# Gated cross-attention followed by a top-2 mixture of eight experts

A Trainium2 kernel in raw Bass, and a series of changes to it. Each change is traced through the code, then its result is given.

The kernel walks 16 blocks of 128 tokens through normalisation, masked cross-attention and a gated residual, then routes every token to two of eight experts. Sync moves blocks and weights, GpSimd splits weights and gathers rows, ScalarE evaluates activations, VectorE does statistics and routing, and TensorE does the matmuls. VectorE weaves routing steps from a `side` list between the attention steps of each pass; `cum` and `tab` on TensorE turn ranks into a table of token numbers in PSUM, kept in `Tsb`. Nine full expert tiles from the first `EB` = 4 batches are started early, the rest are listed when all batches are routed, and up to 39 tiles run through the expert loop. Explicit semaphores order all engines, with rotating slots for `X`, `XG`, `YT` and the weight loads.

## The inputs

The reference program's inputs, by name, type and shape:

~~~text
x: float32 [8, 256, 512]
ctx_2048: float32 [8, 256, 512]
mask_BxS2_bk0: bool [8, 256]
g_xattn: float32 [1]
g_ffn: float32 [1]
L0_ffn_w_router: float32 [8, 512]
L0_ffn_w_gate: float32 [8, 192, 512]
L0_ffn_w_up: float32 [8, 192, 512]
L0_ffn_w_down: float32 [8, 512, 192]
~~~

## The kernel

This version passes the check below. Parts that the changes do not touch are left out, as marked.

~~~python
import concourse.bass as bass
from concourse import mybir
from concourse.alu_op_type import AluOpType as ALU
from contextlib import ExitStack, nullcontext
B, S, D = 8, 256, 512
T = B * S
E, I = 8, 192
NTK = 16
NT = 39
NTP = 40
NF = 2 * T // 128
KC = 4
DW = 520
NB = 5
ROWS = T + 128 * NB
NU = 5 * E
NST = 8
SPLIT = [0, 1, 1, 3, 2, 3, 3, 2, 3, 3, 2, 3, 3, 3, 2, 3, 3]
EB = 4
NE = 4 * EB - 7
NEP = (NE + 3) // 4 * 4
NL = 32
NXT = 7
EPS = 1e-5
RB = 6
SIDES = [(2, 2, 5), (2, 2, 3), (1, 1, 2), (1, 1, 2), (2, 2, 2), (2, 2, 3), (1, 3, 4), (2, 1, 2)] + [(0, 0, 0)] * 31
AHEAD = 12
SCALE = float(D) ** -0.5
def flamingo(nc, x, ctxn, ctxt, mask, gates, wr, wgu, wd1, wd2, cst, cstb, out):
    fp32 = mybir.dt.float32
    f32r = mybir.dt.float32r
    bf16 = mybir.dt.bfloat16
    i32 = mybir.dt.int32
    u32 = mybir.dt.uint32
    ACT = mybir.ActivationFunctionType
    AX = mybir.AxisListType
    x2s = nc.dram_tensor("x2s", [T, DW], fp32, kind="Internal").ap()
    ctx = ExitStack()
    with ctx:
        def sb(name, shape, dt=fp32, where=None):
            return (where or ctx).enter_context(nc.sbuf_tensor(name, shape, dt))
        def pb(name):
            return ctx.enter_context(nc.psum_tensor(name, [128, 512], fp32))
        def sem(name):
            return ctx.enter_context(nc.semaphore(name))
# ... lines 46 to 52 left out
        CS = sb("CS", [128, 525])
# ... lines 54 to 68 left out
        CB = sb("CB", [128, 272], bf16)
# ... lines 70 to 73 left out
        WR = sb("WR", [128, KC, E])
# ... lines 75 to 84 left out
        GB = sb("GB", [128, 10])
# ... lines 86 to 88 left out
        MS = sb("MS", [128, 8, 2, E], bf16)
        ERE = sb("ERE", [1, NEP], i32)
        ERL = sb("ERL", [1, NL], i32)
        IXE = sb("IXE", [128, NEP], i32)
        IXI = sb("IXI", [128, NL], i32)
        IXG = sb("IXG", [128, NL], i32)
        TF = sb("TF", [1, 30])
        TW = sb("TW", [1, 30])
        TE = sb("TE", [1, NE - 1])
        TV = sb("TV", [1, NE - 1])
        TNE = sb("TNE", [1, 1], i32)
        TN = sb("TN", [1, 2], i32)
        LN = sb("LN", [1, 1], i32)
# ... lines 102 to 104 left out
        WS = sb("WS", [128, 2, 512])
        TA = sb("TA", [128, 4, 128], f32r)
        TB = sb("TB", [128, 4, 128], f32r)
# ... lines 108 to 119 left out
        OH = sb("OH", [128, 2, 2, E])
# ... lines 121 to 138 left out
        EJ = sb("EJ", [128, NTP, E])
# ... lines 140 to 142 left out
        X = sb("X", [128, NXT, D], where=a)
        CT = sb("CT", [128, 2, KC, S], where=a)
        CX = sb("CX", [128, 2, 2, D], where=a)
        XL = sb("XL", [128, D], where=a)
        XLT = sb("XLT", [128, 2, KC, 128], where=a)
        P = sb("P", [128, 2, S], where=a)
        PT = sb("PT", [128, 2, 2, 128], where=a)
# ... lines 150 to 152 left out
        NX = 6
        XG = sb("XG", [128, NX, DW], where=b_)
# ... lines 155 to 157 left out
        SG = sb("SG", [128, 2, I], where=b_)
        H = sb("H", [128, 2, 256], where=b_)
# ... lines 160 to 162 left out
        YT = sb("YT", [128, NB, D], where=b_)
        b_.close()
        A0, A1, S0, S1, PO, PL, PC, PTB = [pb(n) for n in ("A0", "A1", "S0", "S1", "PO", "PL", "PC", "PTB")]
        SC = [S0, S1]
        def xg(j):
            return (j + 2) % NX
        s_c = sem("s_c")
# ... lines 170 to 251 left out
        def part(u):
            return u // 5, (u % 5 if u < NU - 5 else (u - 1) % 5)
        def wunit(u):
            e, n = part(u)
            if n < 3:
                c = slice(1536 * e + 512 * n, 1536 * e + 512 * n + 512)
                return wgu[3 * e + n], WGlf[:, c].bitcast(fp32), WGhf[:, c], WGlf[:, c]
            if n == 4:
                return wd2[e], WS[:, e % 2, :], WD2[:, e, :], WD2[64:128, e, :]
            return wd1[e], WD1l[:, e, :].bitcast(fp32), WD1h[:, e, :], WD1l[:, e, :]
        def units(s):
            return range(*[min(NU, sum(SPLIT[:max(0, n)])) for n in (s, s + 1)])
        STEPS = NTK + 9
        def tiles_of(eng):
            eng.wait_ge(s_ln, 1)
            return eng.value_load(LN[0:1, 0:1], min_val=NF, max_val=NT)
        def lives(eng, n, j):
            return eng.If(n > j) if j >= NF else nullcontext()
        @block.sync
        def _(sp):
            def loadx(k):
                if k >= NXT:
                    sp.wait_ge(s_so[k % NXT], 16 * (k // NXT))
                    sp.wait_ge(s_y2, k - NXT + 1)
                sp.dma_start(X[:, k % NXT, :], x[k // 2][:, k % 2, :]).then_inc(s_x[k % NXT], 16)
            def loadct(b):
                if b >= 2:
                    sp.wait_ge(s_sc, 2 * (b - 1))
                sp.dma_start(CT[:, b % 2, :, :], ctxt[b]).then_inc(s_ct[b % 2], 16)
            def loadcx(b):
                if b >= 2:
                    sp.wait_ge(s_pv, 2 * (b - 1))
                sp.dma_start(CX[:, b % 2, :, :], ctxn[b]).then_inc(s_cx[b % 2], 16)
            def rows(to, k):
                return to[k // 2 * S:(k // 2 + 1) * S, :].rearrange("(p i) d -> p i d", i=2)[:, k % 2, :]
            def loadw(u):
                if u >= NST:
                    sp.wait_ge(s_wh, u - NST + 1)
                if part(u)[1] == 4 and u >= 10:
                    sp.wait_ge(s_wl, 5 * part(u)[0] - 5)
                sp.dma_start(wunit(u)[1], wunit(u)[0]).then_inc(s_ws[u % NST], 16)
            loadx(0)
            sp.dma_start(CS[:, :], cst).then_inc(s_c, 16)
            sp.dma_start(mrow[:], mask).then_inc(s_m, 16)
            sp.dma_start(gr[:, :], gates).then_inc(s_m, 16)
            sp.dma_start(CB[:, :], cstb).then_inc(s_cb2, 16)
            loadx(1)
            loadct(0)
            loadcx(0)
            loadx(2)
            sp.dma_start(WR[:, :, :], wr).then_inc(s_cb2, 16)
            loadx(3)
            loadct(1)
# ... lines 305 to 309 left out
            for s in range(STEPS + 2):
# ... lines 311 to 319 left out
                if 0 <= k < NTK:
                    sp.wait_ge(s_y2, k + 1)
                    sp.dma_start(rows(x2s, k)[:, 0:D], Y2[:, k % 2, :]).then_inc(s_sy[k % 2], 16)
                k = s - 3
                if 0 <= k < NTK:
                    sp.wait_ge(s_x2, k + 1)
                    sp.dma_start(rows(out, k), X[:, k % NXT, :]).then_inc(s_so[k % NXT], 16)
                if s >= 9 and s % 2 == 1 and (s - 9) // 2 < B:
                    b = (s - 9) // 2
                    sp.wait_ge(s_cb, b + 1)
                    sp.dma_start(x2s[b * S:(b + 1) * S, D:DW].rearrange("(p i) d -> p i d", i=2),
                                 comb[:, 2 * b:2 * b + 2, :]).then_inc(s_scb[b >= EB], 16)
            live = tiles_of(sp)
            for i in range(NB):
                sp.wait_ge(s_add[i], 16 * ((NF + NB - 1 - i) // NB))
            for j in range(NF, NT):
                with lives(sp, live, j):
                    sp.wait_ge(s_add[j % NB], 16 * (j // NB + 1))
            for j in range(NT - NX, NT):
                with lives(sp, live, j - NX):
                    sp.wait_ge(s_g[j % NX], 16 * (j // NX + 1))
        @block.gpsimd
        def _(pool):
            pool.wait_ge(s_c, 16)
            last = [None]
            def settle():
                if last[0]:
                    pool.wait_ge(*last[0])
# ... lines 348 to 351 left out
            def lo(u):
                pool.wait_ge(s_wh, u + 1)
                _, raw, hi, low = wunit(u)
                half = part(u)[1] == 4
                p = slice(64, 128) if half else slice(0, 128)
                if half:
                    settle()
                pool.tensor_tensor(out=low, in0=raw[p], in1=hi[p].bitcast(fp32), op=ALU.subtract).then_inc(s_wl, 1)
                last[0] = (s_wl, u + 1)
                if half:
                    settle()
            def odds(b):
                pool.wait_ge(s_dd, b + 1)
                pool.wait_ge(s_cb, b)
                pool.tensor_tensor(out=e2[:, :, 0], in0=euler.to_broadcast([128, 2]), in1=dd[:, :, 0], op=ALU.pow)\
                    .then_inc(s_e2, 1)
            def gather(j):
                if j >= NX:
                    pool.wait_ge(s_tx, j - NX + 1)
                    pool.wait_ge(s_cj, j - NX + 1)
                rows, at = (x2s[0:EB * S, :], IXE[:, j:j + 1]) if j < NE else (x2s, IXG[:, j - NE:j - NE + 1])
                pool.indirect_dma_start(out=XG[:, xg(j), :], out_offset=None, in_=rows,
                                        in_offset=bass.IndirectOffsetOnAxis(ap=at, axis=0))\
                    .then_inc(s_g[j % NX], 16)
            def landed(n):
                for i in range(NB):
                    if (n + NB - 1 - i) // NB:
                        pool.wait_ge(s_add[i], 16 * ((n + NB - 1 - i) // NB))
            def stored(*tiles):
                pool.wait_ge(s_y2, max(tiles) + 1)
                for k in tiles:
                    pool.wait_ge(s_so[k % NXT], 16 * (k // NXT + 1))
            def fence(j):
                bits, i = (early, j - 1) if j < NE else (turns[(j - NE - 1) // 15], (j - NE - 1) % 15)
                with pool.If((bits & (1 << i)) != 0):
                    landed(j)
            rstd(mv1, 0, rs1, s_st1, s_rs1)
            rstd(mv1, 1, rs1, s_st1, s_rs1)
            for s in range(NTK + 3):
                for u in units(s - 1)[0:1]:
                    lo(u)
                if 0 <= s - 3 < NTK:
                    rstd(mv2, s - 3, rs2, s_st2, s_rs2)
                if s == NTK + 2:
# ... lines 396 to 402 left out
                if s == NTK:
                    pool.wait_ge(s_ixe, 1)
                    pool.wait_ge(s_sy[0], 16 * EB)
                    pool.wait_ge(s_sy[1], 16 * EB)
                    pool.wait_ge(s_scb[0], 16 * EB)
                    stored(9, 10)
                    gather(0)
# ... lines 410 to 420 left out
            for j in range(NT):
                with lives(pool, live, j):
# ... lines 423 to 433 left out
                    if j + NX == NE:
                        pool.wait_ge(s_ixg, 1)
                        pool.wait_ge(s_sy[0], 16 * 8)
                        pool.wait_ge(s_sy[1], 16 * 8)
                        pool.wait_ge(s_scb[1], 16 * (B - EB))
                    if j + NX < NT:
                        gather(j + NX)
# ... lines 441 to 447 left out
        def _(act):
# ... lines 449 to 480 left out
            def x2ln(k):
                act.wait_ge(s_nb2, k + 1)
                if k >= 2:
                    act.wait_ge(s_t2, k - 1)
                    act.wait_ge(s_sy[k % 2], 16 * (k // 2))
                act.activation(Y2[:, k % 2, :], X[:, k % NXT, :], ACT.Identity, bias=nb2[:, k:k + 1],
                               scale=rs2[:, k:k + 1]).then_inc(s_y2, 1)
            def hi(u):
                act.wait_ge(s_ws[u % NST], 16 * (u // NST + 1))
                act.activation(wunit(u)[2], wunit(u)[1], ACT.Copy).then_inc(s_wh, 1)
            def weigh(b):
                act.wait_ge(s_dd, b + 1)
# ... lines 493 to 506 left out
            def hhi(j):
                act.wait_ge(s_th, j + 1)
                if j >= 2:
                    act.wait_ge(s_dn, j - 1)
                act.activation(HTh[:, j % 2, :, :], SC[j % 2][:, 0:256].rearrange("p (k c) -> p k c", k=2),
                               ACT.Copy).then_inc(s_hh, 1)
            def yev(j):
                act.wait_ge(s_dn, j + 1)
                act.wait_ge(s_cj, j + 1)
                if j >= NB:
                    act.wait_ge(s_add[j % NB], 16 * (j // NB))
                act.activation(YT[:, j % NB, :], PO[:, :], ACT.Copy, scale=cj[:, j % 4:j % 4 + 1])\
                    .then_inc(s_y, 1)
# ... lines 520 to 542 left out
            x2ln(14)
            live = None
            for j in range(NT):
                with lives(act, live, j):
                    silu(j)
                    if j < 2:
                        ev2(14 + j)
                    if j == AHEAD:
                        live = tiles_of(act)
                    if j + 1 < NT:
                        xhi(j + 1)
                    if j == 0:
                        x2ln(15)
                    if j >= 1:
                        yev(j - 1)
                    hhi(j)
                    if j == 7:
                        act.wait_ge(s_ejp, 1)
                        act.wait_ge(s_er, 1)
                        act.activation(EJ[:, NE:NT, :],
                                       PL[:, 64:64 + (NT - NE) * E].rearrange("p (j e) -> p j e", e=E), ACT.Copy,
                                       scale=GB[:, 8:9]).then_inc(s_ej, 1)
            for j in range(NF, NT + 1):
                with act.If(live == j):
                    yev(j - 1)
        @block.vector
        def _(dve):
            chain = [0]
            def link(ins):
                chain[0] += 1
                ins.then_inc(s_d, 1)
# ... lines 574 to 583 left out
            def need(n):
                dve.wait_ge(s_d, n)
            def stats(src, mv, k, s_out):
# ... lines 587 to 591 left out
                need(n)
                dve.tensor_scalar(mv[:, k, 1:2], mv[:, k, 1:2], EPS, None, ALU.add).then_inc(s_out, 1)
                yield
            def st1(k):
                dve.wait_ge(s_x[k % NXT], 16 * (k // NXT + 1))
                yield from stats(X[:, k % NXT, :], mv1, k, s_st1)
            def nbias(mv, rs, nb, k, s_in, s_out):
                dve.wait_ge(s_in, k + 1)
                dve.tensor_scalar(nb[:, k:k + 1], mv[:, k, 0:1], rs[:, k:k + 1], -1.0, ALU.mult, ALU.mult)\
                    .then_inc(s_out, 1)
                yield
            def rowmax(k):
# ... lines 604 to 606 left out
                need(n)
                dve.tensor_scalar(nmx[:, k:k + 1], nmx[:, k:k + 1], -SCALE, None, ALU.mult).then_inc(s_mx, 1)
                yield
            done = {}
            def norm(k):
                if k == 0:
                    dve.wait_ge(s_gb, 1)
                    dve.tensor_copy(GB[:, :], PC[:, 0:10]).then_inc(s_gbc, 1)
                    dve.wait_ge(s_gbc, 1)
                dve.wait_ge(s_ex, k + 1)
# ... lines 617 to 621 left out
                yield
            def x2(k):
                need(done[k])
                dve.wait_ge(s_pv, k + 1)
                xt = X[:, k % NXT, :]
                dve.scalar_tensor_tensor(out=xt, in0=PO[:, :], scalar=rinv[:, k:k + 1], in1=xt,
                                         op0=ALU.mult, op1=ALU.add).then_inc(s_x2, 1)
                yield
                dve.wait_ge(s_x2, k + 1)
                yield from stats(xt, mv2, k, s_st2)
            def top2(b):
                dve.wait_ge(s_rt, 2 * b + 2)
                for i in range(2):
                    n = mark(dve.max(out=mx[:, i, :], in_=PL[:, 8 * i:8 * i + 8]))
                    yield
                need(n)
                for i in range(2):
                    last = dve.max_index(out=ix[:, i, :], in_max=mx[:, i, :], in_values=PL[:, 8 * i:8 * i + 8])
                    if i == 0:
                        yield
                last.then_inc(s_lc, 1)
                yield
                if b:
                    dve.wait_ge(s_e2, b)
                dve.tensor_tensor(dd[:, :, :], mx[:, :, 1:2], mx[:, :, 0:1], ALU.subtract).then_inc(s_dd, 1)
                yield
            def ranks(b):
                dve.wait_ge(s_lc, b + 1)
                n = mark(dve.tensor_tensor(OH[:, :, :, :], io8,
                                           ix[:, :, 0:2].unsqueeze(3).to_broadcast([128, 2, 2, E]), ALU.is_equal))
                yield
                need(n)
                dve.tensor_tensor(MS[:, b, :, :], OH[:, :, 0, :], OH[:, :, 1, :], ALU.add).then_inc(s_ms, 1)
                yield
                if b >= RB:
                    return
                dve.wait_ge(s_ms, b + 1)
                dve.wait_ge(s_rn, b + 1)
                n = mark(dve.tensor_tensor(Rt[:, :], Rn[:, b, :], MS[:, b, 0, :], ALU.add))
                yield
                need(n)
                dve.tensor_tensor(Rn[:, b + 1, :], Rt[:, :], MS[:, b, 1, :], ALU.add).then_inc(s_rn, 1)
                yield
            def slots(b):
                dve.wait_ge(s_cum, b + 1)
                dve.tensor_tensor(pr[:, :, :, :], OH[:, :, :, :],
                                  PC[:, 0:16].rearrange("p (i e) -> p i e", i=2).unsqueeze(2)
                                  .to_broadcast([128, 2, 2, E]), ALU.mult).then_inc(s_cr, 1)
                yield
                dve.wait_ge(s_cr, b + 1)
                n = mark(dve.reduce_sum(sl[:, :, :], pr[:, :, :, :], AX.X))
                yield
                need(n)
                n = mark(dve.tensor_scalar(Qi[:, :, :], sl[:, :, :], 1.0 / 128, -0.49609375, ALU.mult, ALU.add))
                yield
                need(n)
                n = mark(dve.scalar_tensor_tensor(out=rr[:, :, :], in0=Qi[:, :, :], scalar=-128.0, in1=sl[:, :, :],
                                                  op0=ALU.mult, op1=ALU.add))
                yield
                if b:
                    dve.wait_ge(s_tab, b)
                dve.tensor_tensor(TA[:, :, :], io128.unsqueeze(1).to_broadcast([128, 4, 128]),
                                  Qi[:, :, :].rearrange("p i k -> p (i k)").unsqueeze(2).to_broadcast([128, 4, 128]),
                                  ALU.is_equal)
                yield
                need(n)
                for i in range(2):
                    for k in range(2):
                        dve.tensor_scalar(TB[:, 2 * i + k, :], io128, rr[:, i, k:k + 1],
                                          tv[:, 2 * b + i:2 * b + i + 1], ALU.is_equal, ALU.mult).then_inc(s_oh, 1)
                        yield
            def coefs(b):
                dve.wait_ge(s_e2, b + 1)
                n = mark(dve.tensor_scalar(den[:, :, :], e2[:, :, :], 1.0, None, ALU.add))
                yield
                need(n)
                n = mark(dve.reciprocal(cc[:, :, 0:1], den[:, :, :]))
                yield
                need(n)
                n = mark(dve.tensor_tensor(cc[:, :, 1:2], cc[:, :, 0:1], e2[:, :, :], ALU.mult))
                yield
                need(n)
                n = mark(dve.tensor_tensor(pc[:, :, :, :], OH[:, :, :, :],
                                           cc[:, :, :].unsqueeze(3).to_broadcast([128, 2, 2, E]), ALU.mult))
                yield
                need(n)
                dve.tensor_tensor(comb[:, 2 * b:2 * b + 2, :], pc[:, :, 0, :], pc[:, :, 1, :], ALU.add)\
                    .then_inc(s_cb, 1)
                yield
            def chosen(turn, counts, half, lqx, n):
                dve.tensor_scalar(nti[:, :], counts, 1.0 / 128, half, ALU.mult, ALU.add).then_inc(s_nti, 1)
                yield
                dve.wait_ge(s_nti, turn)
                n0 = mark(dve.tensor_copy(ntf[:, :], nti[:, :]))
                yield
                need(n0)
                n0 = mark(dve.tensor_tensor(pn[:, :, :], lte, ntf[:, :].unsqueeze(1).to_broadcast([128, 2, E]),
                                            ALU.mult))
                yield
                need(n0)
                n0 = mark(dve.reduce_sum(sv[:, :], pn[:, :, :], AX.X))
                yield
                need(n0)
                n0 = mark(dve.tensor_scalar(bad[:, :], sv[:, 1:2], lq, 1000.0, ALU.is_le, ALU.mult))
                yield
                need(n0)
                n0 = mark(dve.scalar_tensor_tensor(out=jq[:, :], in0=sv[:, 0:1], scalar=lqx, in1=bad[:, :],
                                                   op0=ALU.add, op1=ALU.add))
                yield
                need(n0)
                n0 = mark(dve.tensor_scalar(sel[:, 0:n], io40[:, 0:n], jq[:, 0:1], None, ALU.is_equal))
                yield
                need(n0)
                dve.tensor_tensor(selE[:, 0:n, :], sel[:, 0:n].unsqueeze(2).to_broadcast([128, n, E]),
                                  eq8.unsqueeze(1).to_broadcast([128, n, E]), ALU.mult).then_inc(s_sel, 1)
                yield
            def braid(p, q):
                for _ in p:
                    next(q, None)
                    yield
                yield from q
            def queue(*parts):
                for p in parts:
                    yield from p
            side = []
            def weave(main, every):
                def step():
                    while side:
                        if next(side[0], side) is not side:
                            return
                        side.pop(0)
                wait = 0
                for _ in main:
                    for _ in range(wait):
                        step()
                    wait = 2 if every else 1
                while every > 1 and side:
                    step()
# ... lines 760 to 766 left out
            link(dve.tensor_reduce(va[:, :], mrow[:, :], AX.X, ALU.max))
            dve.tensor_scalar(mb[0:B, :], mbf, va[:, 0:1], None, ALU.mult).then_inc(s_mb, 1)
            dve.wait_ge(s_gt, 1)
            link(dve.tensor_scalar(gv[:, 0:8], ident[0:B, 0:B], va[:, 0:1], gt[:, 0:1], ALU.mult, ALU.mult))
            dve.tensor_scalar(gv[:, 8:9], ident[0:B, 0:1], gt[:, 1:2], None, ALU.mult).then_inc(s_gv, 1)
            for _ in queue(st1(1), nbias(mv1, rs1, nb1, 1, s_rs1, s_nb1)):
                pass
            def table():
                dve.wait_ge(s_tab, EB)
                dve.tensor_copy(Tsb[:, :], PTB[:, 0:128]).then_inc(s_tsb, 1)
                yield
            def first_tiles():
# ... lines 779 to 789 left out
                yield
            def taken():
                dve.wait_ge(s_ere, 1)
                n = mark(dve.tensor_tensor(TE[:, :], ERE[:, 1:NE], ERE[:, 0:NE - 1], ALU.not_equal))
                yield
                need(n)
                n = mark(dve.tensor_tensor(TV[:, :], TE[:, :], bit[0:1, 0:NE - 1], ALU.mult))
                yield
                need(n)
                n = mark(dve.reduce_sum(TE[:, 0:1], TV[:, :], AX.X))
                yield
                need(n)
                dve.tensor_copy(TNE[:, :], TE[:, 0:1]).then_inc(s_tne, 1)
                yield
                dve.wait_ge(s_inc, 1)
                n = mark(dve.tensor_tensor(pn[:, :, :], lte, inc[:, :].unsqueeze(1).to_broadcast([128, 2, E]),
                                           ALU.mult))
                yield
                need(n)
                n = mark(dve.reduce_sum(sv[:, :], pn[:, :, :], AX.X))
                yield
                need(n)
                n = mark(dve.tensor_scalar(bad[:, :], sv[:, 1:2], lq, 1000.0, ALU.is_gt, ALU.mult))
                yield
                need(n)
                n = mark(dve.scalar_tensor_tensor(out=jq[:, :], in0=sv[:, 0:1], scalar=-1.0, in1=bad[:, :],
                                                  op0=ALU.mult, op1=ALU.add))
                yield
                need(n)
                lql_at.append(mark(dve.scalar_tensor_tensor(out=lql[:, :], in0=lq, scalar=sv[:, 1:2], in1=jq[:, :],
                                                            op0=ALU.subtract, op1=ALU.add)))
                yield
            def last_tiles():
                dve.wait_ge(s_tab, B)
                dve.tensor_tensor(Tsb[:, :], PTB[:, 0:128], Tsb[:, :], ALU.add).then_inc(s_tsb, 1)
                yield
                dve.wait_ge(s_ixp, 1)
                dve.tensor_scalar(IXG[:, :], PC[:, 0:NL], float(T), float(T - 1), ALU.add, ALU.min).then_inc(s_ixg, 1)
                yield
                n = mark(dve.scalar_tensor_tensor(out=zz, in0=PC[:, 0:NL], scalar=0.0, in1=padr[:, 0:NL],
                                                  op0=ALU.is_equal, op1=ALU.mult))
                yield
                need(n)
                dve.scalar_tensor_tensor(out=IXI[:, :], in0=PC[:, 0:NL], scalar=float(T), in1=zz,
                                         op0=ALU.add, op1=ALU.add).then_inc(s_ixi, 1)
                yield
                dve.wait_ge(s_ejp, 1)
                dve.tensor_copy(ERL[:, :], PL[0:1, 16:16 + NL]).then_inc(s_er, 1)
                yield
                n = mark(dve.reduce_sum(lnf[:, :], ntf[0:1, :], AX.X))
                yield
                need(n)
                dve.tensor_copy(LN[:, :], lnf[:, :]).then_inc(s_ln, 1)
                yield
                dve.wait_ge(s_er, 1)
                n = mark(dve.tensor_tensor(TF[:, :], ERL[:, 1:31], ERL[:, 0:30], ALU.not_equal))
                yield
                need(n)
                n = mark(dve.tensor_tensor(TW[:, :], TF[:, :], bit[0:1, :], ALU.mult))
                yield
                need(n)
                n = mark(dve.reduce_sum(TF[:, 0:2], TW[:, :].rearrange("p (g b) -> p g b", g=2), AX.X))
                yield
                need(n)
                dve.tensor_copy(TN[:, :], TF[:, 0:2]).then_inc(s_tn, 1)
                yield
            lql_at = []
            def whole():
                dve.wait_ge(s_cum, EB)
                yield from chosen(1, PC[:, 16:24], -0.49609375, lq, NE)
            def left():
                need(lql_at[0])
                dve.wait_ge(s_cnt, 1)
                yield from chosen(2, PL[:, 0:8], 0.49609375, lql[:, 0:1], NL)
            def xlo(j):
                dve.wait_ge(s_xh, j + 1)
                dve.tensor_tensor(XTl[:, j % 2, :, :], A0[:, :].rearrange("p (k c) -> p k c", k=KC),
                                  XTh[:, j % 2, :, :].bitcast(fp32), ALU.subtract).then_inc(s_xlo, 1)
            def mul(j):
                dve.wait_ge(s_sg, j + 1)
                if j >= 2:
                    dve.wait_ge(s_th, j - 1)
                dve.tensor_tensor(H[:, j % 2, 0:I], SG[:, j % 2, :], SC[j % 2][:, I:2 * I], ALU.mult)
                dve.tensor_tensor(H[:, j % 2, I:256], SG[:, j % 2, 128:I], SC[j % 2][:, I + 128:2 * I], ALU.mult)\
                    .then_inc(s_h, 1)
# ... lines 875 to 884 left out
            for s in range(NTK + 1):
                main = []
                if 0 <= s - 3 < NTK:
                    main.append(x2(s - 3))
                if s == 2 * EB + 8:
                    main.append(table())
                if s + 2 < NTK:
                    main.append(st1(s + 2))
                if 0 <= s - 3 < NTK:
                    main.append(nbias(mv2, rs2, nb2, s - 3, s_rs2, s_nb2))
                if 0 <= s - 1 < NTK:
                    main.append(rowmax(s - 1))
                if s == 2 * EB + 8:
                    main.append(first_tiles())
                if s + 2 < NTK:
                    main.append(nbias(mv1, rs1, nb1, s + 2, s_rs1, s_nb1))
                if 0 <= s - 1 < NTK:
                    main.append(norm(s - 1))
                if s >= 6 and s % 2 == 0:
                    side.append(top2((s - 6) // 2))
                if s == 2 * EB + 6:
                    side.append(braid(slots(EB - 1), whole()))
                elif s >= 8 and s % 2 == 0:
                    side.append(slots((s - 8) // 2))
                if s >= 6 and s % 2 == 0:
                    side.append(ranks((s - 6) // 2))
                if s >= 7 and s % 2 == 1:
                    side.append(coefs((s - 7) // 2))
                weave(queue(*main), s >= NTK)
            def steps(n):
                for _ in range(n):
                    while side and next(side[0], side) is side:
                        side.pop(0)
            def first_xlo():
                xlo(0)
                yield
            side += [coefs(5), top2(6), taken()]
            weave(queue(x2(14), first_xlo(), nbias(mv2, rs2, nb2, 14, s_rs2, s_nb2), x2(15)), 2)
            side += [slots(5), ranks(6), coefs(6),
                     braid(slots(6), queue(top2(7), braid(ranks(7), coefs(7)))),
                     braid(slots(7), left()), last_tiles()]
            live = None
            for j in range(NT):
                with lives(dve, live, j):
                    mul(j)
                    if j == 0:
                        for _ in nbias(mv2, rs2, nb2, 15, s_rs2, s_nb2):
                            pass
                    if j == AHEAD:
                        live = tiles_of(dve)
                    steps(SIDES[j][0])
                    if j + 1 < NT:
                        xlo(j + 1)
                    dve.wait_ge(s_g[j % NX], 16 * (j // NX + 1))
                    if j == NE:
                        dve.wait_ge(s_ej, 1)
                    coef(j)
                    steps(SIDES[j][1])
                    hlo(j)
                    steps(SIDES[j][2])
        @block.tensor
        def _(pe):
            def warm(n, m=CB[:, 0:128]):
                for _ in range(n):
                    pe.matmul(S0[:, 0:128], m, m, start=True, stop=True)
# ... lines 950 to 956 left out
            def tp(k):
                pe.wait_ge(s_ex, k + 1)
                for c in range(2):
                    m = pe.transpose(SC[k % 2][:, 256 + 128 * c:384 + 128 * c],
                                     P[:, k % 2, 128 * c:128 * c + 128], ident)
                m.then_inc(s_tp, 1)
            def score(k):
                b = k // 2
                pe.wait_ge(s_xt, k + 1)
                pe.wait_ge(s_ct[b % 2], 16 * (b // 2 + 1))
                if k >= 2:
                    pe.wait_ge(s_pt, k - 1)
                pe.matmul(SC[k % 2][:, 0:S], idb[:, b:b + 1].to_broadcast([128, 128]), mb[:, :], start=True, stop=False)
                for c in range(KC):
                    m = pe.matmul(SC[k % 2][:, 0:S], XLT[:, k % 2, c, :], CT[:, b % 2, c, :],
                                  start=False, stop=(c == KC - 1))
                m.then_inc(s_sc, 1)
            def pv(k):
                b = k // 2
                pe.wait_ge(s_pt, k + 1)
                pe.wait_ge(s_cx[b % 2], 16 * (b // 2 + 1))
                if k:
                    pe.wait_ge(s_x2, k)
                for c in range(2):
                    m = pe.matmul(PO[:, :], PT[:, k % 2, c, :], CX[:, b % 2, c, :], start=(c == 0), stop=(c == 1))
                m.then_inc(s_pv, 1)
            def t2(k):
                pe.wait_ge(s_y2, k + 1)
                if k:
                    pe.wait_ge(s_y2t, k)
                for c in range(KC):
                    m = pe.transpose(A1[:, 128 * c:128 * c + 128], Y2[:, k % 2, 128 * c:128 * c + 128], ident)
                m.then_inc(s_t2, 1)
            def rt(k):
                pe.wait_ge(s_y2t, k + 1)
                b, i = k // 2, k % 2
                if i == 0 and b:
                    pe.wait_ge(s_lc, b)
                for c in range(KC):
                    m = pe.matmul(PL[:, 8 * i:8 * i + 8], Y2T[:, c, :], WR[:, c, :], start=(c == 0), stop=(c == KC - 1))
                m.then_inc(s_rt, 1)
            def cum(b):
                pe.wait_ge(s_ms, b + 1)
                if b:
                    pe.wait_ge(s_cr, b)
                else:
                    pe.wait_ge(s_gbc, 1)
                if b == EB - 1:
                    pe.wait_ge(s_rn, EB + 1)
                    pe.matmul(PC[:, 16:24], onesb, Rn[:, EB, :], start=True, stop=True)
                if b == EB:
                    pe.wait_ge(s_nti, 1)
                pe.wait_ge(s_rn, min(b, RB) + 1)
                for i in range(2):
                    o = PC[:, 8 * i:8 * i + 8]
                    pe.matmul(o, tri, MS[:, b, i, :], start=True, stop=False)
                    pe.matmul(o, onesb, ebr, start=False, stop=False)
                    for t in range(2 * RB, 2 * b) if b > RB else ():
                        pe.matmul(o, onesb, MS[:, t // 2, t % 2, :], start=False, stop=False)
                    if i:
                        pe.matmul(o, onesb, MS[:, b, 0, :], start=False, stop=False)
                    m = pe.matmul(o, onesb, Rn[:, min(b, RB), :], start=False, stop=True)
                m.then_inc(s_cum, 1)
            def tab(b):
                for n in range(4):
                    pe.wait_ge(s_oh, 4 * b + n + 1)
                    if b == EB and n == 0:
                        pe.wait_ge(s_tsb, 1)
                    m = pe.matmul(PTB[:, 0:128], TA[:, n, :], TB[:, n, :], start=(b in (0, EB) and n == 0),
                                  stop=(b in (EB - 1, B - 1) and n == 3))
                m.then_inc(s_tab, 1)
            zeros = MS[:, :, :, :].rearrange("p b i e -> p (b i e)")
            pe.wait_ge(s_ms0, 1)
            pe.wait_ge(s_c, 16)
            def first_list():
                pe.wait_ge(s_xt, NTK)
                pe.wait_ge(s_sel, 1)
                pe.wait_ge(s_tsb, 1)
                pe.matmul(A0[:, 0:NEP], Tsb[:, :], sel[:, 0:NEP], start=True, stop=True)
                pe.matmul(A0[0:1, 16:16 + NEP], eq, sel[:, 0:NEP], start=True, stop=True)
                pe.matmul(A0[:, 32:32 + NE * E], onesb, selE[:, 0:NE, :].rearrange("p j e -> p (j e)"),
                          start=True, stop=True).then_inc(s_ixpe, 1)
            def count():
                pe.wait_ge(s_ms, B)
                pe.wait_ge(s_lc, B)
                for t in range(2 * RB, 2 * B):
                    pe.matmul(PL[:, 0:8], onesb, MS[:, t // 2, t % 2, :], start=(t == 2 * RB), stop=False)
                pe.matmul(PL[:, 0:8], onesb, Rn[:, RB, :], start=False, stop=True).then_inc(s_cnt, 1)
            def last_list():
                pe.wait_ge(s_sel, 2)
                pe.matmul(PL[0:1, 16:16 + NL], eq, sel[:, :], start=True, stop=True)
                pe.matmul(PL[:, 64:64 + (NT - NE) * E], onesb,
                          selE[:, 0:NT - NE, :].rearrange("p j e -> p (j e)"), start=True, stop=True)\
                    .then_inc(s_ejp, 1)
            def last_rows():
                pe.wait_ge(s_cr, B)
                pe.wait_ge(s_tsb, 2)
                pe.matmul(PC[:, 0:NL], Tsb[:, :], sel[:, :], start=True, stop=True).then_inc(s_ixp, 1)
            for s in range(NTK):
                t1(s)
                if s == 0:
                    warm(20, zeros)
                if s >= 2:
                    tp(s - 2)
                if s == 1:
                    pe.wait_ge(s_cb2, 32)
                    pe.wait_ge(s_mb, 1)
                if s >= 1:
                    score(s - 1)
                if s == 1:
                    pe.wait_ge(s_gv, 1)
                    for h in range(2):
                        m = pe.matmul(PC[64 * h:64 * h + 64, 0:10], ones64[0:B, :], gv[:, :], start=True, stop=True)
                    m.then_inc(s_gb, 1)
                if s >= 4:
                    rt(s - 4)
                if s >= 2:
                    pv(s - 2)
                if s >= 3:
                    t2(s - 3)
                if s >= 7 and s % 2 == 1:
                    cum((s - 7) // 2)
                if s >= 9 and s % 2 == 1:
                    tab((s - 9) // 2)
            tp(14)
            score(15)
            first_list()
            pv(14)
            rt(12)
            t2(13)
            tp(15)
            def experts(j, numbers, i):
                found = nc.values_load_multi_w_load_instructions(
                    numbers[0:1, i:i + 4], engines=[mybir.EngineType.PE], min_val=0, max_val=E - 1,
                    skip_runtime_bounds_check_because="each is a column number below E, picked by a one-hot product")[1]
                return {j + i: found[i] for i in range(4)}
            def tx(j):
                pe.wait_ge(s_g[j % NX], 16 * (j // NX + 1))
                if j:
                    pe.wait_ge(s_xlo, j)
                for c in range(KC):
                    m = pe.transpose(A0[:, 128 * c:128 * c + 128],
                                     XG[:, xg(j), 128 * c:128 * c + 128], ident)
                m.then_inc(s_tx, 1)
            def gu(j, e):
# ... lines 1102 to 1118 left out
            def down(j, e):
# ... lines 1120 to 1122 left out
                else:
                    pe.wait_ge(s_x2, NTK)
                pe.wait_ge(s_hh, j + 1)
                pe.matmul(o, HTh[:, j % 2, 0, :], WD1h[:, bass.ds(e, 1), :], start=True, stop=False)
# ... lines 1127 to 1138 left out
            rt(13)
            own, live = experts(0, ERE, 0), None
            pe.wait_ge(s_wl, NU)
            for j in range(NT):
                with lives(pe, live, j):
                    gu(j, own[j])
                    if j == 0:
                        t2(14)
                    if j == 1:
                        t2(15)
                        rt(14)
                    if j + 1 < NT:
                        tx(j + 1)
                    if j == 0:
                        cum(5)
                    if j == 2:
                        tab(5)
                        cum(6)
                    if j == 4:
                        cum(7)
                        count()
                    if j == 5:
                        tab(6)
                    if j == 6:
                        last_list()
                        tab(7)
                    if j % 2 == 1 and 2 * j + 2 < NEP:
                        own.update(experts(2 * j + 2, ERE, 2 * j + 2))
                    if j == NE - 1:
                        pe.wait_ge(s_er, 1)
                    if j >= NE - 1 and (j - NE) % 2 == 1 and 2 * (j - NE) + 2 < NT - NE:
                        i = 2 * (j - NE) + 2
                        own.update(experts(NE + i, ERL, i))
                    if j == AHEAD + NT - NF:
                        live = tiles_of(pe)
# ... lines 1174 to 1185 left out
def _consts():
# ... lines 1187 to 1193 left out
    c[:, 272:304] = np.tile(np.arange(8), 4)[None, :]
# ... lines 1195 to 1206 left out
def kernel(**inputs):
# ... lines 1208 to 1237 left out
    for name, v in arrays.items():
        feed[f"in_{name}"] = v
        args.append(nc.dram_tensor(f"in_{name}", v.shape, mybir.dt.from_np(v.dtype), kind="ExternalInput").ap())
    args.append(nc.dram_tensor("out_0", (ROWS, D), mybir.dt.float32, kind="ExternalOutput").ap())
# ... lines 1242 to 1245 left out
~~~

## The check

Each version is built for the chip and then run in the instruction-level simulator with its race detector on. The run must end, and the outputs must be finite and agree with the reference within bounds. A version can fail by a data race (a PSUM bank conflict among them), a semaphore race, a deadlock, NaN or inf, wrong values, a read of memory that it has not written, or a refusal by the build. The simulator fills memory that was never written with NaN and refuses most reads of bytes that still belong to an earlier tile.

## Change 1, to the kernel above

~~~diff
--- before.py
+++ after.py
@@ -369,8 +369,8 @@
                 if j >= NX:
                     pool.wait_ge(s_tx, j - NX + 1)
                     pool.wait_ge(s_cj, j - NX + 1)
-                rows, at = (x2s[0:EB * S, :], IXE[:, j:j + 1]) if j < NE else (x2s, IXG[:, j - NE:j - NE + 1])
-                pool.indirect_dma_start(out=XG[:, xg(j), :], out_offset=None, in_=rows,
+                at = IXE[:, j:j + 1] if j < NE else IXG[:, j - NE:j - NE + 1]
+                pool.indirect_dma_start(out=XG[:, xg(j), :], out_offset=None, in_=x2s,
                                         in_offset=bass.IndirectOffsetOnAxis(ap=at, axis=0))\
                     .then_inc(s_g[j % NX], 16)
             def landed(n):
~~~

The early gathers, j below NE, now name all of x2s as their source instead of x2s[0:EB * S, :], with the same IXE offsets. Two things are to be checked: whether each early gather stays ordered against the stores into x2s rows from EB * S on that may still be pending, and whether every row number in IXE selects the same, already stored row under the wider source.

Ahead of gather(0) the Pool queue waits for s_sy[0], s_sy[1] and s_scb[0], each at 16 * EB = 64. x2ln(k) waits for `s_sy[k % 2]` at `16 * (k // 2)`, so two stores of one parity never overlap, and 64 on both means that blocks 0 to 7 have landed. s_scb[0] counts only the four comb stores with b below EB. Rows 0 to 1023 are then complete in all 520 columns, and later early gathers stand behind the same waits. Pending stores fill rows from 1024 on, and a gather reads only the rows its offsets name.

Both sources start at row 0 of x2s with pitch DW = 520, so a row number gives one address under either. first_list forms the early numbers from Tsb, which table() copied when s_tab reached EB, so it holds tokens of batches 0 to 3. Of their 2048 entries the eight experts leave at most 896 outside full tiles, so 9 = NE full tiles exist and no selected slot is empty. Every number is below 1024, and each gather reads stored rows.

Verdict: it passes the check.

Result: the version passed the check.

## Change 2, to the kernel above

~~~diff
--- before.py
+++ after.py
@@ -821,7 +821,7 @@
                 yield
             def last_tiles():
                 dve.wait_ge(s_tab, B)
-                dve.tensor_tensor(Tsb[:, :], PTB[:, 0:128], Tsb[:, :], ALU.add).then_inc(s_tsb, 1)
+                dve.tensor_copy(Tsb[:, :], PTB[:, 0:128]).then_inc(s_tsb, 1)
                 yield
                 dve.wait_ge(s_ixp, 1)
                 dve.tensor_scalar(IXG[:, :], PC[:, 0:NL], float(T), float(T - 1), ALU.add, ALU.min).then_inc(s_ixg, 1)
~~~

In last_tiles, Tsb is now overwritten with a copy of PTB[:, 0:128] instead of receiving the sum of PTB and its old contents. Two things are to be checked: whether PTB holds the contributions of all B batches when s_tab reaches B, given tab's start flags, and whether Tsb holds every first-half entry that last_rows selects through sel.

tab(b) issues four matmuls into PTB[:, 0:128] with `start=(b in (0, EB) and n == 0)`. The PSUM page of the Trainium skill states that such a first matmul clears the bank's written bits and overwrites its outputs, while later ones add. tab(0) to tab(3) therefore build one sum, and tab(4) at n = 0 replaces it. When s_tab reaches B = 8, PTB holds batches 4 to 7 only, 4 * 256 * 2 = 2048 entries.

Batches 0 to 3 own another 2048 entries, which table() copied to Tsb when s_tab stood at EB. The early tiles use NE * 128 = 1152 of them, and 896 are left to the late list. The new copy erases these from Tsb before last_rows multiplies Tsb by sel.

For each such slot PC holds 0. IXG becomes min(0 + 2048, 2047), and zz treats the slot as padding, so IXI gets T plus a padr value instead of a token's row. 896 expert results never reach their tokens in batches 0 to 3, and the output is wrong there.

Verdict: it gives wrong values.

Result: the version gave wrong values.

~~~text
output 0 (8, 256, 512): relative error 1.653e-01 (under 2e-2 is asked for); farthest at (2, 140, 90): -0.17895004153251648 for 2.377152681350708
~~~

## Change 3, on top of change 1

~~~diff
--- before.py
+++ after.py
@@ -23,7 +23,7 @@
 NXT = 7
 EPS = 1e-5
 RB = 6
-SIDES = [(2, 2, 5), (2, 2, 3), (1, 1, 2), (1, 1, 2), (2, 2, 2), (2, 2, 3), (1, 3, 4), (2, 1, 2)] + [(0, 0, 0)] * 31
+SIDES = [(2, 2, 5), (2, 2, 3)] + [(3, 2, 5)] * 6 + [(3, 2, 4)] * 3 + [(0, 0, 0)] * 28
 AHEAD = 12
 SCALE = float(D) ** -0.5
 def flamingo(nc, x, ctxn, ctxt, mask, gates, wr, wgu, wd1, wd2, cst, cstb, out):
@@ -285,8 +285,6 @@
             def rows(to, k):
                 return to[k // 2 * S:(k // 2 + 1) * S, :].rearrange("(p i) d -> p i d", i=2)[:, k % 2, :]
             def loadw(u):
-                if u >= NST:
-                    sp.wait_ge(s_wh, u - NST + 1)
                 if part(u)[1] == 4 and u >= 10:
                     sp.wait_ge(s_wl, 5 * part(u)[0] - 5)
                 sp.dma_start(wunit(u)[1], wunit(u)[0]).then_inc(s_ws[u % NST], 16)
@@ -556,9 +554,8 @@
                     if j >= 1:
                         yev(j - 1)
                     hhi(j)
-                    if j == 7:
+                    if j == 6:
                         act.wait_ge(s_ejp, 1)
-                        act.wait_ge(s_er, 1)
                         act.activation(EJ[:, NE:NT, :],
                                        PL[:, 64:64 + (NT - NE) * E].rearrange("p (j e) -> p j e", e=E), ACT.Copy,
                                        scale=GB[:, 8:9]).then_inc(s_ej, 1)
@@ -821,7 +818,7 @@
                 yield
             def last_tiles():
                 dve.wait_ge(s_tab, B)
-                dve.tensor_tensor(Tsb[:, :], PTB[:, 0:128], Tsb[:, :], ALU.add).then_inc(s_tsb, 1)
+                dve.tensor_copy(Tsb[:, :], PTB[:, 0:128]).then_inc(s_tsb, 1)
                 yield
                 dve.wait_ge(s_ixp, 1)
                 dve.tensor_scalar(IXG[:, :], PC[:, 0:NL], float(T), float(T - 1), ALU.add, ALU.min).then_inc(s_ixg, 1)
@@ -854,12 +851,8 @@
                 dve.tensor_copy(TN[:, :], TF[:, 0:2]).then_inc(s_tn, 1)
                 yield
             lql_at = []
-            def whole():
-                dve.wait_ge(s_cum, EB)
-                yield from chosen(1, PC[:, 16:24], -0.49609375, lq, NE)
             def left():
                 need(lql_at[0])
-                dve.wait_ge(s_cnt, 1)
                 yield from chosen(2, PL[:, 0:8], 0.49609375, lql[:, 0:1], NL)
             def xlo(j):
                 dve.wait_ge(s_xh, j + 1)
@@ -903,7 +896,7 @@
                 if s >= 6 and s % 2 == 0:
                     side.append(top2((s - 6) // 2))
                 if s == 2 * EB + 6:
-                    side.append(braid(slots(EB - 1), whole()))
+                    side.append(braid(slots(EB - 1), chosen(1, PC[:, 16:24], -0.49609375, lq, NE)))
                 elif s >= 8 and s % 2 == 0:
                     side.append(slots((s - 8) // 2))
                 if s >= 6 and s % 2 == 0:
@@ -918,11 +911,10 @@
             def first_xlo():
                 xlo(0)
                 yield
-            side += [coefs(5), top2(6), taken()]
-            weave(queue(x2(14), first_xlo(), nbias(mv2, rs2, nb2, 14, s_rs2, s_nb2), x2(15)), 2)
-            side += [slots(5), ranks(6), coefs(6),
+            side += [coefs(5), top2(6), taken(), slots(5), ranks(6), coefs(6),
                      braid(slots(6), queue(top2(7), braid(ranks(7), coefs(7)))),
                      braid(slots(7), left()), last_tiles()]
+            weave(queue(x2(14), first_xlo(), nbias(mv2, rs2, nb2, 14, s_rs2, s_nb2), x2(15)), 1)
             live = None
             for j in range(NT):
                 with lives(dve, live, j):
@@ -1020,10 +1012,8 @@
             def tab(b):
                 for n in range(4):
                     pe.wait_ge(s_oh, 4 * b + n + 1)
-                    if b == EB and n == 0:
-                        pe.wait_ge(s_tsb, 1)
-                    m = pe.matmul(PTB[:, 0:128], TA[:, n, :], TB[:, n, :], start=(b in (0, EB) and n == 0),
-                                  stop=(b in (EB - 1, B - 1) and n == 3))
+                    m = pe.matmul(PTB[:, 0:128], TA[:, n, :], TB[:, n, :], start=(b == 0 and n == 0),
+                                  stop=(b == B - 1 and n == 3))
                 m.then_inc(s_tab, 1)
             zeros = MS[:, :, :, :].rearrange("p b i e -> p (b i e)")
             pe.wait_ge(s_ms0, 1)
@@ -1155,10 +1145,9 @@
                         tab(5)
                         cum(6)
                     if j == 4:
+                        tab(6)
                         cum(7)
                         count()
-                    if j == 5:
-                        tab(6)
                     if j == 6:
                         last_list()
                         tab(7)
~~~

The change removes waits on s_wh, s_er, s_cum, s_cnt and s_tsb, accumulates PTB as one group that last_tiles copies, and reschedules the side work and tab(6). Two things are to be checked: whether left() reads PL[:, 0:8] only after count() has finished writing it, and whether at most one loadw transfer is outstanding on each s_ws semaphore when hi waits on it.

braid runs slots(7) to its first yield and then left() at once, so the last wait on TensorE before the read of PL[:, 0:8] is s_cum at 8. cum(7) raises that count, and count() issues its five matmuls into PL[:, 0:8] behind cum(7). This wait does not cover them: left() has lost its order against count(). The place lies at j == 4, behind `pe.wait_ge(s_wl, NU)`, which needs all 40 weight units loaded, so the weight loads are met first.

Units 0 and 8 share s_ws[0], since NST = 8. hi(0) waits for it at 16 and then raises s_wh to 1; load 8 used to wait for that. Now loadw(8) has no wait of its own, because part(8) is (1, 3) and the remaining condition asks for 4. SP issues both transfers, and each adds 16 engine by engine.

Eight completions of load 0 and eight of load 8 already make 16, which the DMA page of the Trainium skill describes for a shared semaphore. hi(0)'s wait can pass on either update, with its weights not yet landed: a semaphore race.

Verdict: it fails with a semaphore race.

Result: the version failed with a semaphore race.

~~~text
SemaphoreRace: SP (I-78) increments semaphore 114:s_ws0 from 16 to 32 and is not ordered after Activation (I-1320)'s wait for it >= 16, which can be met by SP (I-65) (incremented it to 16) and also by this update: on hardware the wait may pass after either.
~~~

## Change 4, to the kernel above

This one passes the check and is taken as given; later changes start from it.

~~~diff
--- before.py
+++ after.py
@@ -903,7 +903,7 @@
                 if s >= 6 and s % 2 == 0:
                     side.append(top2((s - 6) // 2))
                 if s == 2 * EB + 6:
-                    side.append(braid(slots(EB - 1), whole()))
+                    side.append(braid(slots(EB - 1), chosen(1, PC[:, 16:24], -0.49609375, lq, NE)))
                 elif s >= 8 and s % 2 == 0:
                     side.append(slots((s - 8) // 2))
                 if s >= 6 and s % 2 == 0:
@@ -918,11 +918,10 @@
             def first_xlo():
                 xlo(0)
                 yield
-            side += [coefs(5), top2(6), taken()]
-            weave(queue(x2(14), first_xlo(), nbias(mv2, rs2, nb2, 14, s_rs2, s_nb2), x2(15)), 2)
-            side += [slots(5), ranks(6), coefs(6),
+            side += [coefs(5), top2(6), taken(), slots(5), ranks(6), coefs(6),
                      braid(slots(6), queue(top2(7), braid(ranks(7), coefs(7)))),
                      braid(slots(7), left()), last_tiles()]
+            weave(queue(x2(14), first_xlo(), nbias(mv2, rs2, nb2, 14, s_rs2, s_nb2), x2(15)), 1)
             live = None
             for j in range(NT):
                 with lives(dve, live, j):
~~~

## Change 5, on top of change 4

~~~diff
--- before.py
+++ after.py
@@ -903,7 +903,7 @@
                 if s >= 6 and s % 2 == 0:
                     side.append(top2((s - 6) // 2))
                 if s == 2 * EB + 6:
-                    side.append(braid(slots(EB - 1), chosen(1, PC[:, 16:24], -0.49609375, lq, NE)))
+                    side.append(braid(slots(EB - 1), whole()))
                 elif s >= 8 and s % 2 == 0:
                     side.append(slots((s - 8) // 2))
                 if s >= 6 and s % 2 == 0:
~~~

The change puts whole() back beside slots(EB - 1), so a wait for s_cum to reach EB again precedes chosen's first instruction. Two things are to be checked: whether cum(EB - 1) can raise s_cum to EB without any vector instruction queued behind that wait, and whether PC[:, 16:24] is written before chosen reads it and PC stays free of later cum writes until s_nti rises.

braid advances slots(EB - 1) first, and its opening line `dve.wait_ge(s_cum, b + 1)` asks for 4 with b = 3. whole() is entered right after, with no step between, so `dve.wait_ge(s_cum, EB)`, also 4, finds its count reached; whole() adds no yield either. cum(3) needs s_ms at 4 and s_rn at 5 from ranks(3) and s_cr at 3 from slots(2). Both were queued at s = 12, the braid at s = 14, and step() exhausts side[0] before the next entry. Ahead of cum(3) the tensor queue has pv(11) and t2(10), which need x2(10) and the nbias of block 10, main work of s = 13. Nothing needed stands behind the wait.

cum(3) writes PC[:, 16:24] first and raises s_cum on its last matmul. Matmuls complete in program order, as the TensorE page of the Trainium skill states, and the later start flags clear bits, not data. The counts are therefore in place when chosen reads them. cum(4) then waits for s_cr at 4 and, under `if b == EB`, for s_nti at 1, which chosen's first instruction raises, so PC stays untouched until that read is done.

Verdict: it passes the check.

Result: the version passed the check.
